# A change to a kernel

A Trainium2 kernel in raw Bass. Each change is traced through the code before it is run; then its result is given, and at the end why.

## The inputs

The reference program's inputs, by name, type and shape:

~~~text
x: float32 [64, 128, 256]
adj: int32 [128, 128]
L0_gnn_W: float32 [256, 128]
L0_gnn_a: float32 [2, 128, 1]
L0_ffn_Wq: float32 [256, 512]
L0_ffn_Wgate: float32 [256, 4]
L0_ffn_Wk: float32 [256, 512]
L0_ffn_Wv: float32 [256, 512]
L0_ffn_Wb: float32 [256, 8]
L0_ffn_Wa: float32 [256, 8]
L0_ffn_A_log: float32 [8]
L0_ffn_dt_bias: float32 [8]
L0_ffn_Wg: float32 [256, 512]
L0_ffn_o_norm_weight: float32 [64]
L0_ffn_Wo: float32 [512, 256]
L1_gnn_Wq: float32 [256, 256]
L1_gnn_bq: float32 [256]
L1_gnn_Wk: float32 [256, 256]
L1_gnn_bk: float32 [256]
L1_gnn_Wv: float32 [256, 256]
L1_gnn_bv: float32 [256]
L1_gnn_Wo: float32 [256, 256]
L1_gnn_bo: float32 [256]
L1_ffn_expert_sel: float32 [32, 256]
L1_ffn_keys: float32 [32, 256, 128]
L1_ffn_values: float32 [32, 128, 256]
~~~

## The kernel

This version passes the check below. Parts that the changes do not touch are left out, as marked.

~~~python
from contextlib import ExitStack
import numpy as np
import concourse.bass as bass
from concourse import mybir
ALU = mybir.AluOpType
ACT = mybir.ActivationFunctionType
AX = mybir.AxisListType
F32 = mybir.dt.float32
BF16 = mybir.dt.bfloat16
I32 = mybir.dt.int32
U32 = mybir.dt.uint32
P = 128
D = 256
F1 = 128
H = 8
DK = 64
# ... lines 17 to 33 left out
OFFD = BK * NB_ * (NB_ - 1) // 2
# ... lines 35 to 40 left out
class Count:
    def __init__(self, ctx, nc, name, per, unit=1, again=False):
        self.sem = ctx.enter_context(nc.semaphore(name))
        self.per, self.unit, self.first = per, unit, int(again)
    def at(self, turn, k):
        assert k or self.first or (isinstance(turn, int) and turn)
        return turn * (self.per * self.unit) + (k * self.unit + self.first)
def start_at_one(engine, counts):
    for count in counts:
# ... lines 50 to 53 left out
        self.count, self.engine, self.turn, self.k = count, engine, turn, 0
# ... lines 55 to 62 left out
def hold(engine):
    engine.nop(nofuse=True)
def constants(nc, ctx, dram):
    def sb(name, shape, dt=F32):
        return ctx.enter_context(nc.sbuf_tensor(name, shape, dt))
# ... lines 68 to 70 left out
        "before": sb("before", [P, P], BF16),
        "ones_bf": sb("ones_bf", [P, P], BF16),
        "ones": sb("ones", [P, P]),
        "after": sb("after", [P, P]),
# ... lines 75 to 96 left out
    made = c["made"] = ctx.enter_context(nc.semaphore("const_made"))
    zeroed = ctx.enter_context(nc.semaphore("const_zeroed"))
    params = ctx.enter_context(nc.semaphore("params_loaded"))
    steps = ctx.enter_context(nc.semaphore("const_steps"))
    acted = ctx.enter_context(nc.semaphore("const_exp"))
    reached = ctx.enter_context(nc.semaphore("const_reached"))
    with nc.Block() as block:
        @block.sync
        def _(sp):
# ... lines 106 to 110 left out
        def _(pool):
# ... lines 112 to 137 left out
        def _(act):
# ... lines 139 to 141 left out
        def _(dve):
# ... lines 143 to 174 left out
def phase_rows(nc, c, dram, NB):
# ... lines 176 to 178 left out
    def sb(name, shape, dt=F32):
        return ctx.enter_context(nc.sbuf_tensor(name, shape, dt))
    def count(name, per, unit=1, again=False):
        counts.append(Count(ctx, nc, "a_" + name, per, unit, again))
        return counts[-1]
    with ctx:
# ... lines 185 to 191 left out
        mv = sb("a_mv", [P, U, 2])
        var = sb("a_var", [P, U])
        rstd = sb("a_rstd", [P, U])
        xn = sb("a_xn", [P, U, D])
# ... lines 196 to 268 left out
        w_in = ctx.enter_context(nc.semaphore("a_w_in"))
        att_ready = ctx.enter_context(nc.semaphore("a_att_ready"))
# ... lines 271 to 273 left out
        rstd_ready = count("rstd_ready", 2)
# ... lines 275 to 322 left out
        with nc.Block() as block:
            @block.sync
            def _(sp):
# ... lines 326 to 397 left out
            def _(pe):
# ... lines 399 to 408 left out
                with pe.Fori(0, TURNS) as it:
# ... lines 410 to 497 left out
                    for u in range(U):
# ... lines 499 to 507 left out
                        for t in range(2):
                            prods = ps[:, u, 0:HG].rearrange("p g (t k a i) -> p t g k a i", t=2, k=NB_, a=2)
                            for k in range(NB_):
                                rows = slice(P * t + BK * k, P * t + BK * k + BK)
                                for q in range(HQ):
                                    for g in range(HG):
                                        h = HQ * g + q
                                        part = slice(DK * (h % 2), DK * (h % 2) + DK)
# ... lines 516 to 519 left out
            def _(act):
                a = nc.scalar
                with act.Fori(0, TURNS) as it:
# ... lines 523 to 540 left out
                    for n, bank in enumerate((1, 2, 0, 1)):
                        for u in range(U):
                            act.wait_ge(proj_ps.sem, proj_ps.at(it, n * U + u + 1))
                            a.activation(tanh[:, u, n], ps[:, u, bank], ACT.Tanh, scale=0.5).then_inc(tanh_ready.sem, 1)
# ... lines 545 to 549 left out
                    for at, (n, u) in enumerate(PERMUTED):
# ... lines 551 to 562 left out
                        if n < 2:
                            dst = vs[:, u, n]
                        elif n == 6:
                            dst = krow[:, u]
                        else:
                            which, half = (0, n - 2) if n < 4 else (1, n - 4)
                            dst = kqT[:, u, which, 2 * half:2 * half + 2]
                        a.activation(dst, ps[:, u, n % 3], ACT.Copy).then_inc(perm_sb.sem, 1)
# ... lines 571 to 586 left out
            def _(pool):
                g = nc.gpsimd
                def deviations(it, n):
                    pool.wait_ge(var_ready.sem, var_ready.at(it, n + 1))
                    g.tensor_tensor(rstd[:], var[:], c["minus_half"][:, 0:U], ALU.pow).then_inc(rstd_ready.sem, 1)
# ... lines 592 to 625 left out
            def _(dve):
# ... lines 627 to 634 left out
                def layernorm(src, it, n):
# ... lines 636 to 642 left out
                    v.tensor_scalar(var[:], mv[:, :, 1], LN_EPS, None, ALU.add).then_inc(var_ready.sem, 1)
                    dve.wait_ge(rstd_ready.sem, rstd_ready.at(it, n + 1))
                    if n == 0:
                        dve.wait_ge(x1nT_ps.sem, x1nT_ps.at(it, 0))
                    for u in range(U):
                        v.tensor_scalar(xn[:, u], src[:, u], mv[:, u, 0:1], rstd[:, u:u + 1],
                                        ALU.subtract, ALU.mult).then_inc(xn_ready.sem, 1)
# ... lines 650 to 654 left out
                def turn(it, following):
                    chain = Chain(dve_step, dve, it)
                    def project(first, last):
                        for n in range(first, last):
                            for u in range(U):
                                dve.wait_ge(tanh_ready.sem, tanh_ready.at(it, n * U + u + 1))
                                dst = (qk[:, u, 0], qk[:, u, 1], vv[:, u], gg[:, u])[n]
                                v.scalar_tensor_tensor(dst, tanh[:, u, n], 1.0, ps[:, u, (1, 2, 0, 1)[n]], ALU.add,
                                                       ALU.mult).then_inc(proj_sb.sem, 1)
# ... lines 664 to 687 left out
                    v.tensor_tensor(ez[:, :, 0:E0], sm_proj[:, :, 0:E0], lmax[:].unsqueeze(2).to_broadcast([P, U, E0]),
                                    ALU.subtract)
# ... lines 690 to 726 left out
                    project(0, 2)
# ... lines 728 to 742 left out
                    project(2, 4)
# ... lines 744 to 751 left out
                    chain.done(v.tensor_tensor(onehot[:], from_e[:, :, :, 0:E0], from_e[:, :, :, 1:E0 + 1], ALU.subtract))
# ... lines 753 to 767 left out
                    for u in range(U):
                        dve.wait_ge(decay_ready.sem, decay_ready.at(it, u + 1))
                        for n, dst in enumerate((acomp, pcomp)):
                            last = v.tensor_tensor(dst[:, u].rearrange("p g t k i -> p (g t k) i"),
# ... lines 772 to 779 left out
        with nc.Block() as block:
            @block.gpsimd
            def _(pool):
                for semaphore in [w_in, att_ready] + [each.sem for each in counts]:
                    pool.sem_clear(semaphore)
def phase_mix(nc, c, dram, NB):
    ctx = ExitStack()
    counts = []
    def sb(name, shape, dt=F32):
        return ctx.enter_context(nc.sbuf_tensor(name, shape, dt))
    def count(name, per, unit=1, again=False):
        counts.append(Count(ctx, nc, "c_" + name, per, unit, again))
        return counts[-1]
# ... lines 793 to 798 left out
    with ctx:
# ... lines 800 to 841 left out
        ps = ctx.enter_context(nc.psum_tensor("c_ps", [P, 8, 512], F32))
        pulled = ps[:, 0:HG, 0:NB_ * DK].rearrange("p g (k d) -> p k g d", d=DK)
        solved = ps[:, 2:2 + HG, 0:NB_ * DK].rearrange("p g (k d) -> p k g d", d=DK)
        FILL = 4
        w_in = ctx.enter_context(nc.semaphore("c_w_in"))
# ... lines 847 to 885 left out
        betas_loaded = ctx.enter_context(nc.semaphore("b_betas_loaded"))
        betas_ps = ctx.enter_context(nc.semaphore("b_betas_ps"))
        betas_sb = ctx.enter_context(nc.semaphore("b_betas_sb"))
        x_made = ctx.enter_context(nc.semaphore("b_x_made"))
# ... lines 890 to 900 left out
        def multiply_on(waits, engine, steps, lo, hi, prod, at, s):
# ... lines 902 to 906 left out
            row = x_of[:, s:s + 1, lo:hi, 0:cols].to_broadcast([P, rows, hi - lo, cols])
            waits.wait_ge(steps.sem, steps.at(at, 2 * (s % SET)))
            engine.tensor_tensor(p, factor, row, ALU.mult).then_inc(steps.sem, 1)
        def subtract_on(waits, engine, steps, lo, hi, prod, at, s):
# ... lines 911 to 916 left out
            engine.tensor_tensor(below, below, p, ALU.subtract).then_inc(steps.sem, 1)
        def key_part(q):
            return slice(DK * (q % 2), DK * (q % 2) + DK)
# ... lines 920 to 923 left out
        def block_cols(k):
            return slice(HK * k, HK * k + HK)
        def head_cols(k, g):
            return slice(HK * k + DK * g, HK * k + DK * g + DK)
# ... lines 928 to 944 left out
        def part(place, ahead):
# ... lines 946 to 950 left out
        with nc.Block() as block:
            @block.sync
            def _(sp):
# ... lines 954 to 977 left out
                def load_systems(g):
                    sp.dma_start(a_in[:], dram["acomp"][bass.ds(g * GROUP, GROUP)].rearrange("b p t h i -> p b (t h) i")).then_inc(a_loaded.sem, 16)
                def store_inverse(g):
                    sp.dma_start(dram["inv"][bass.ds(g * GROUP, GROUP)].rearrange("b p t h i -> p b (t h i)"),
                                 inv_out[:].rearrange("p (b s) i -> p b (s i)", b=GROUP)).then_inc(inv_stored.sem, 16)
                def turn(it, before, following, place):
# ... lines 984 to 994 left out
                    if part(place, IN) == GROUP - 1 and works(place, IN + 1):
# ... lines 996 to 998 left out
                    if following is not None:
                        if part(place, 1) == 0:
# ... lines 1001 to 1020 left out
                    if part(place, OUT) == GROUP - 1 and works(place, OUT):
# ... lines 1022 to 1047 left out
            def _(pe):
                mm, tr = nc.tensor.matmul, nc.tensor.transpose
                def products(it, t):
                    pe.wait_ge(kq_in[t].sem, kq_in[t].at(it, 1))
                    hold(pe)
                    for k in range(NB_ - 1):
                        at, n = off_at(k, k + 1), P - BK * (k + 1)
                        for q in range(HQ):
                            for g in range(HG):
                                dst = ps[quad(held(q, g)), FILL + 2 + g, 0:2 * OFFD].rearrange("p (a s) -> p a s", a=2)
                                last = mm(dst[:, :, at:at + n], kqT[key_part(q), t, 0, pair_of(q, g), BK * k:BK * k + BK],
# ... lines 1059 to 1075 left out
                def solve(it, t, k, src):
                    for q in range(HQ):
                        for g in range(HG):
                            last = mm(solved[quad(held(q, g)), k, g], inv[quad(q), t, NB_ * g + k], src[quad(q), DK * g:DK * g + DK],
# ... lines 1080 to 1111 left out
                def project(it):
                    pe.wait_ge(yT_ready.sem, yT_ready.at(it, 1))
                    for k in range(4):
                        last = mm(ps[:, FILL, 0:D], yT[:, k], wo[:, k], start=k == 0, stop=k == 3)
                    last.then_inc(out_ps.sem, 1)
# ... lines 1117 to 1176 left out
                def turn(it, before, following, entering, leaving):
# ... lines 1178 to 1224 left out
                    if before is not None:
                        project(before)
# ... lines 1227 to 1239 left out
                def tail(it):
# ... lines 1241 to 1250 left out
                    project(it)
# ... lines 1252 to 1265 left out
            def _(act):
# ... lines 1267 to 1282 left out
                def stage_systems(it, place):
                    act.wait_ge(a_loaded.sem, a_loaded.at(group(place, IN), 1))
                    act.wait_ge(sys_ps.sem, sys_ps.at(it + (IN - 1), 1))
                    now = slice(SET * part(place, IN), SET * part(place, IN) + SET)
                    a.activation(a_now[:], a_in[:].rearrange("p b s i -> p i (b s)")[:, now], ACT.Copy).then_inc(a_ready.sem, 1)
                def keep_inverse(at, bank, now, stored_before):
# ... lines 1289 to 1291 left out
                    rows = slice(SET * now, SET * now + SET)
# ... lines 1293 to 1298 left out
                def turn(it, before, following, place):
                    take(it, 0, 0)
                    if before is not None:
                        out_sb(before, 1)
                    take(it, 0, 1)
                    if before is not None:
                        rows0(before)
                    take(it, 0, 2)
                    if works(place, IN):
                        stage_systems(it, place)
                    take(it, 0, 3)
                    if before is not None:
                        squares(before)
                    act.wait_ge(state_ps.sem, state_ps.at(it, 1))
                    a.activation(state[:].rearrange("p x g d -> p (x g) d"), ps[:, 0:4, 0:DK], ACT.Copy).then_inc(state_ready.sem, 1)
                    take(it, 1, 0)
                    take(it, 1, 1)
                    if works(place, OUT):
                        keep_inverse(it + OUT, FILL + 3, part(place, OUT), group(place, OUT) if part(place, OUT) == 0 else None)
                    if before is not None:
                        y_sb(before)
                    take(it, 1, 2)
                    out_sb(it, 0)
                    take(it, 1, 3)
# ... lines 1323 to 1330 left out
            def _(pool):
# ... lines 1332 to 1352 left out
                def hand_back(at, now, of):
# ... lines 1354 to 1357 left out
                    rows = slice(SET * now, SET * now + SET)
                    scale = betas[:, bass.ds(of, 1)].rearrange("p a (k r) -> p (a r) k", k=NB_)[:, rows]
                    g.tensor_tensor(x_now[:].rearrange("p r (k c) -> p r k c", c=BK), x_of[:, rows],
                                    scale.unsqueeze(3).to_broadcast([P, SET, NB_, BK]), ALU.mult).then_inc(x_ready.sem, 1)
# ... lines 1362 to 1381 left out
                def second_half(it, place):
                    now = part(place, SOLVED)
                    for s in range(2 if now else 0, SET):
                        step(it + SOLVED, SET * now + s)
                def first_half(it, place):
                    now = part(place, SOLVED + 1)
# ... lines 1388 to 1392 left out
                def turn(it, before, following, place):
                    pool.wait_ge(krow_in.sem, krow_in.at(it, 2))
                    if before is not None:
                        pool.wait_ge(state_ps.sem, state_ps.at(before, 1))
                    g.tensor_tensor(krow_edge[:].rearrange("p (k h d) -> p k h d", k=NB_, d=DK), krow[:].rearrange("p (k h d) -> p k h d", k=NB_, d=DK),
                                    edge[:, 0:NB_ * HG].rearrange("p (k h) -> p k h", k=NB_).unsqueeze(3).to_broadcast([P, NB_, HG, DK]),
                                    ALU.mult).then_inc(krow_ready.sem, 1)
                    if works(place, SOLVED):
                        second_half(it, place)
                    if following is not None:
                        pool.wait_ge(q_ready[1].sem, q_ready[1].at(it, 1))
                        decays(following)
                    if before is not None:
                        norms(before)
                    if works(place, SOLVED):
                        hand_back(it + SOLVED, part(place, SOLVED), group(place, SOLVED))
                    if works(place, SOLVED + 1):
                        first_half(it, place)
# ... lines 1411 to 1415 left out
            def _(dve):
# ... lines 1417 to 1427 left out
                def remainder(it, t, k):
                    dve.wait_ge(rest_ps.sem, rest_ps.at(it, t * (NB_ - 1) + k))
                    src = base1 if t else vs[:, 0]
                    v.tensor_tensor(by_head(rest[:]), by_head(src[:, block_cols(k)]), pulled[:, k], ALU.subtract).then_inc(rest_ready.sem, 1)
# ... lines 1432 to 1440 left out
                def normed(it):
# ... lines 1442 to 1461 left out
                def enter(at, bank, now, of):
                    dve.wait_ge(sys_ps.sem, sys_ps.at(at, 1))
                    if not isinstance(at, int) or at >= GROUP:
# ... lines 1465 to 1467 left out
                    v.tensor_tensor(a_sys[:, SET * now:SET * now + SET].rearrange("p i k c -> p i (k c)"), ps[:, bank].rearrange("p (n s) -> p n s", n=SET),
                                    betas[:, bass.ds(of, 1)].to_broadcast([P, SET, P]), ALU.mult).then_inc(sys_sb.sem, 1)
# ... lines 1470 to 1486 left out
                def turn(it, before, following, place):
                    at, now, solving = it + SOLVED, part(place, SOLVED), works(place, SOLVED)
                    later, then, starting = it + (SOLVED + 1), part(place, SOLVED + 1), works(place, SOLVED + 1) and part(place, SOLVED + 1)
# ... lines 1490 to 1518 left out
                    v.tensor_tensor(base1[:], vs[:, 1], from0[:], ALU.subtract).then_inc(base1_ready.sem, 1)
# ... lines 1520 to 1524 left out
                    if before is not None:
                        normed(before)
                    dve.wait_ge(base1_ready.sem, base1_ready.at(it, 1))
                    remainder(it, 1, 1)
                    if works(place, IN):
                        enter(it + IN, FILL + 2, part(place, IN), group(place, IN))
# ... lines 1531 to 1546 left out
                def tail(it):
                    rows1(it)
                    means(it)
                    normed(it)
# ... lines 1551 to 1556 left out
def phase_experts(nc, c, dram, NB):
# ... lines 1558 to 1563 left out
    def count(name, per, unit=1, again=False):
        counts.append(Count(ctx, nc, "e_" + name, per, unit, again))
        return counts[-1]
    def sb_in(stack):
        return lambda name, shape, dt=F32: stack.enter_context(nc.sbuf_tensor(name, shape, dt))
    with ctx:
        sb = sb_in(ctx)
        acc = sb("e_acc", [P, NB, D])
# ... lines 1572 to 1580 left out
        values_in = ctx.enter_context(nc.semaphore("e_values_in"))
        xs_rows = dram["sorted_x"].rearrange("e r d -> (e r) d")
        ys_rows = dram["sorted_y"].rearrange("t p d -> (t p) d")
        with ExitStack() as attention:
            sb = sb_in(attention)
            wqkv = sb("d_wqkv", [P, 3, 2, D])
            wo = sb("d_wo", [P, 2, D])
            wsel = sb("d_wsel", [P, 2, E1])
            bqk = sb("d_bqk", [P, 2, 2])
            bv = sb("d_bv", [P, D])
            bo = sb("d_bo", [P, D])
            x = sb("d_x", [P, 2, D])
            stats = sb("d_stats", [P, 2, 6])
# ... lines 1594 to 1599 stand in the diff
            qkT = sb("d_qkT", [P, 2, 2, P])
            vals = sb("d_vals", [P, 2, D])
            probs = sb("d_probs", [P, 2, H, P])
            neg_max = sb("d_neg_max", [P, H])
            psum = sb("d_psum", [P, H])
# ... lines 1605 to 1617 left out
            ps = attention.enter_context(nc.psum_tensor("d_ps", [P, 8, 512], F32))
            BOTH, HEADS, OUT = 4, 5, 7
            w_in = attention.enter_context(nc.semaphore("d_w_in"))
            zeros_made = attention.enter_context(nc.semaphore("d_zeros_made"))
            cleared = attention.enter_context(nc.semaphore("d_cleared"))
# ... lines 1623 to 1629 stand in the diff
            v_ps = count("v_ps", 1)
            v_sb = count("v_sb", 1)
            qk_ps = count("qk_ps", 1)
            qk_sb = count("qk_sb", 1)
            s_ps = count("s_ps", 1)
# ... lines 1635 to 1642 left out
            aoT_sb = count("aoT_sb", 1)
            out_ps = count("out_ps", 1)
            out_added = count("out_added", 1)
            sel_ps = count("sel_ps", 1)
            sig_ready = count("sig_ready", 1)
# ... lines 1648 to 1660 stand in the diff
                PAIRS = (NB - 5) // 2
                for s in range(-3, 2):
                    turn(s, s % 2)
                def steady(engine):
                    with engine.Fori(0, PAIRS) as pair:
                        for parity in range(2):
                            turn(pair * 2 + (2 + parity), parity)
# ... lines 1668 to 1673 left out
            with nc.Block() as block:
                @block.sync
                def _(sp):
                    start_at_one(sp, counts)
                    def turn(it):
                        for n in range(2):
                            if not isinstance(it, int):
                                sp.wait_ge(normed.sem, normed.at(it * 2 + (n - 2), 1))
                                sp.wait_ge(residual_ready.sem, residual_ready.at(it * 2 + (n - 2), 1))
                                hold(sp)
                            sp.dma_start(x[:, n], dram["x2"][it * 2 + n]).then_inc(x_in[n].sem, 16)
                        if isinstance(it, int):
                            load_weights()
                            sp.wait_ge(zeros_made, 1)
                            sp.dma_start(dram["sorted_x"][:, 0:P].rearrange("e p d -> p e d"),
                                         zeros[:].unsqueeze(1).to_broadcast([P, E1, D])).then_inc(cleared, 16)
                        sp.dma_start(keys[:, :, bass.ds(it, 1)], dram["L1_ffn_keys"][bass.ds(it, 1)].rearrange("n (k p) f -> p k n f", p=P)).then_inc(values_in, 16)
                        sp.dma_start(values[:, bass.ds(it, 1)], dram["L1_ffn_values"][bass.ds(it, 1)].rearrange("n p f -> p n f")).then_inc(values_in, 16)
# ... lines 1692 to 1707 left out
                def _(pe):
                    mm, tr = nc.tensor.matmul, nc.tensor.transpose
                    pe.wait_ge(w_in, 16 * 9)
                    def score(s):
                        pe.wait_ge(qk_sb.sem, qk_sb.at(s, 1))
                        pe.wait_ge(v_sb.sem, v_sb.at(s, 1))
                        for h in range(H):
                            part = slice(D1 * (h % 4), D1 * (h % 4) + D1)
                            at = P * (h // 4)
                            last = mm(ps[:, h % 4, at:at + P], qkT[part, 0, h // 4], qkT[part, 1, h // 4], start=True, stop=True)
# ... lines 1718 to 1724 left out
                    def turn_rows(s, parity):
                        pe.wait_ge(normed.sem, normed.at(s + 2, 1))
                        for n, (here, rows) in enumerate(((has(s, -1), x3n[:, 1 - parity]), (has(s, 2), xn[:]))):
# ... lines 1728 to 1731 left out
                    def weigh(s, side):
                        pe.wait_ge(probsT_sb.sem, probsT_sb.at(s, 2))
                        for h in range(H):
                            part = slice(D1 * (h % 4), D1 * (h % 4) + D1)
                            last = mm(ps[part, OUT, P * (h // 4):P * (h // 4) + P], vals[:, side, D1 * h:D1 * h + D1], probsT[:, h],
# ... lines 1737 to 1742 left out
                    def project_values(s):
                        for k in range(2):
                            last = mm(ps[:, 1, D:2 * D], bothT[:, 1, k], wqkv[:, 2, k], start=k == 0, stop=k == 1)
                        last.then_inc(v_ps.sem, 1)
# ... lines 1747 to 1751 left out
                    def project(s):
                        for n in range(2):
                            for m in range(2):
                                for k in range(2):
                                    at = 2 * P * n + P * m
                                    last = mm(ps[:, BOTH, at:at + P], wqkv[:, n, k, P * m:P * m + P], bothT[:, 1, k],
                                              start=k == 0, stop=k == 1)
                        last.then_inc(qk_ps.sem, 1)
                    def ranks(s):
                        pe.wait_ge(picked_ready.sem, picked_ready.at(s, 1))
                        if has(s, 1):
# ... lines 1763 to 1766 left out
                    def turn(s, parity):
                        if has(s, 1):
                            score(s + 1)
                        if has(s, 0):
                            turn_probs(s, parity)
                        if has(s, -1) or has(s, 2):
                            turn_rows(s, parity)
                        if has(s, 0):
                            if has(s, -2):
                                pe.wait_ge(settled.sem, settled.at(s - 2, 1))
                            weigh(s, parity)
                        if has(s, -1) or has(s, 2):
                            pe.wait_ge(both_sb.sem, both_sb.at(s + 2, 1))
                        if has(s, 1):
                            pe.wait_ge(masked.sem, masked.at(s + 1, 1))
# ... lines 1782 to 1792 stand in the diff
                @block.scalar
                def _(act):
                    a = nc.scalar
                    act.wait_ge(w_in, 16 * 9)
                    def exponentials(s, side, heads):
                        for h in heads:
# ... lines 1799 to 1805 stand in the diff
                                a.activation(probsT[:, 4 * half:4 * half + 4], ps[:, HEADS + half], ACT.Copy).then_inc(probsT_sb.sem, 1)
                        here = [n for n, ahead in enumerate((-1, 2)) if has(s, ahead)]
                        if here:
                            part = slice(here[0], here[-1] + 1)
                            act.wait_ge(both_ps.sem, both_ps.at(s + 2, 1))
                            a.activation(bothT[:, part], ps[:, BOTH, D * here[0]:D * here[-1] + D], ACT.Copy).then_inc(both_sb.sem, 1)
                        if has(s, 1):
                            act.wait_ge(s_ready.sem, s_ready.at(s + 1, 1))
                            exponentials(s + 1, 1 - parity, range(2))
                        if has(s, 0):
                            act.wait_ge(pv_ps.sem, pv_ps.at(s, 1))
                            a.activation(aoT[:], ps[:, OUT, 0:D], ACT.Copy).then_inc(aoT_sb.sem, 1)
                        if has(s, -1):
                            act.wait_ge(sel_ps.sem, sel_ps.at(s - 1, 1))
                            a.activation(sig_e[:], ps[:, 3, D:D + E1], ACT.Exp, scale=-1.0).then_inc(sig_ready.sem, 1)
                        if has(s, 1):
                            exponentials(s + 1, 1 - parity, range(2, H)).then_inc(exp_ready.sem, 1)
                        if has(s, 2):
                            act.wait_ge(qk_ps.sem, qk_ps.at(s + 2, 1))
                            for n in range(2):
                                for m in range(2):
                                    at = 2 * P * n + P * m
                                    last = a.activation(qkT[:, n, m], ps[:, BOTH, at:at + P], ACT.Identity, bias=bqk[:, n, m:m + 1])
# ... lines 1829 to 1831 left out
                def _(pool):
                    g = nc.gpsimd
                    g.memset(zeros[:], 0.0).then_inc(zeros_made, 1)
                    def scatter(s, side):
                        pool.wait_ge(settled.sem, settled.at(s, 1))
# ... lines 1837 to 1850 stand in the diff
                            heads = slice(4 * half, 4 * half + 4)
                            g.tensor_tensor(probs[:, side, heads], probs[:, side, heads], prec[:, heads].unsqueeze(2).to_broadcast([P, 4, P]),
                                            ALU.mult).then_inc(probs_ready.sem, 1)
                    def turn(s, parity):
                        if has(s, -2):
# ... lines 1856 to 1869 stand in the diff
                    def settle(s, side):
                        dve.wait_ge(ranks_ps.sem, ranks_ps.at(s, 1))
                        steps = Chain(settle_step, dve, s)
                        steps.done(v.tensor_tensor(row_e[:], ps[:, OUT, 0:E1], taken[:], ALU.add))
                        v.tensor_tensor(taken[:], ps[:, OUT, E1:2 * E1], taken[:], ALU.add)
                        steps.done(v.tensor_tensor(onehot[:], onehot[:], row_e[:].unsqueeze(1).to_broadcast([P, 2, E1]), ALU.mult))
                        steps.done(v.tensor_reduce(row_f[:], onehot[:], AX.X, ALU.add))
                        hold(dve)
                        v.tensor_copy(row_x[:, bass.ds(s, 1)].rearrange("p b n -> p (b n)"), row_f[:])
                        v.tensor_copy(row_now[:, side], row_f[:]).then_inc(settled.sem, 1)
                        steps.close()
                    def mask_scores(s, side):
                        dve.wait_ge(s_ps.sem, s_ps.at(s, 1))
                        for r in range(4):
                            last = v.scalar_tensor_tensor(probs[:, side, r:H:4], ps[:, r, 0:2 * P].rearrange("p (h k) -> p h k", h=2),
                                                          SCALE, c["adj_off"][:].unsqueeze(1).to_broadcast([P, 2, P]), ALU.mult, ALU.add)
                        last.then_inc(masked.sem, 1)
                        dve.wait_ge(masked.sem, masked.at(s, 1))
                        v.tensor_reduce(neg_max[:], probs[:, side], AX.X, ALU.max, negate=True).then_inc(s_ready.sem, 1)
                    def add_bias(s, side):
                        dve.wait_ge(v_ps.sem, v_ps.at(s, 1))
                        v.tensor_tensor(vals[:, side], ps[:, 1, D:2 * D], bv[:], ALU.add).then_inc(v_sb.sem, 1)
                    def route(s):
                        steps = Chain(route_step, dve, s)
                        dve.wait_ge(sig_ready.sem, sig_ready.at(s, 1))
                        steps.done(v.tensor_scalar(sig_d[:], sig_e[:], 1.0, None, ALU.add))
                        steps.done(v.reciprocal(sig[:], sig_d[:]))
                        carry(nc, c)
                        steps.done(v.max(top[:], sig[:]))
                        carry(nc, c)
                        steps.done(v.max_index(top_i[:], top[:], sig[:]))
                        hold(dve)
                        v.tensor_copy(weights[:, bass.ds(s, 1)].rearrange("p a c -> p (a c)"), top[:, 0:2])
                        v.tensor_copy(chosen[:, bass.ds(s, 1)].rearrange("p a c -> p (a c)"), top_i[:, 0:2])
                        steps.done(v.tensor_copy(row_f[:], top_i[:, 0:2]))
                        steps.done(v.tensor_tensor(onehot[:], c["row0"][:, 0:E1].unsqueeze(1).to_broadcast([P, 2, E1]),
                                                   row_f[:].unsqueeze(2).to_broadcast([P, 2, E1]), ALU.is_equal))
                        v.tensor_tensor(picked[:], onehot[:, 0], onehot[:, 1], ALU.add).then_inc(picked_ready.sem, 1)
                        steps.close()
                    def row(s):
                        return acc[:, bass.ds(s, 1)].rearrange("p a d -> p (a d)")
                    def add_residual(s):
                        dve.wait_ge(residual_ready.sem, residual_ready.at(s, 1))
                        dve.wait_ge(out_ps.sem, out_ps.at(s, 1))
                        hold(dve)
                        v.tensor_tensor(row(s), ps[:, OUT, D:2 * D], row(s), ALU.add).then_inc(out_added.sem, 1)
# ... lines 1916 to 1965 stand in the diff
                    v.tensor_tensor(earlier[:], numbers.unsqueeze(2).to_broadcast([P, E1, E1]), numbers.unsqueeze(1).to_broadcast([P, E1, E1]), ALU.is_gt)
                    dve.wait_ge(w_in, 16 * 9)
                    run(dve, turn)
        sb = sb_in(ctx)
        SLOTS = 4
        SIDES = 2
        STEP = SLOTS * SIDES
        SHIFTED = 4
        ps = ctx.enter_context(nc.psum_tensor("e_ps", [P, SIDES, 4, 512], F32))
# ... lines 1975 to 1992 left out
        with nc.Block() as block:
            @block.tensor
            def _(pe):
# ... lines 1996 to 2001 left out
            def _(dve):
# ... lines 2003 to 2008 left out
                steps.done(v.tensor_tensor(held_by[:], taken[:], home[:], ALU.subtract))
# ... lines 2010 to 2018 left out
                steps.done(v.tensor_tensor(row_at[:], slot, for_slots(start[:]), ALU.subtract))
                v.tensor_tensor(is_in[:], is_in[:], past[:], ALU.subtract)
# ... lines 2021 to 2025 left out
                v.scalar_tensor_tensor(shifts[:, 0], start[:], float(P), home[:], ALU.mult, ALU.subtract)
# ... lines 2027 to 2029 left out
                steps.done(v.scalar_tensor_tensor(shifts[:, 2], tiles[:], float(P), shifts[:, 2], ALU.mult, ALU.subtract))
# ... lines 2031 to 2034 left out
        sb = sb_in(ctx)
# ... lines 2036 to 2043 left out
        shift = sb("e_shift", [P, 3, 2 * SHIFTED])
# ... lines 2045 to 2065 left out
        with nc.Block() as block:
            @block.sync
            def _(sp):
                start_at_one(sp, expert_counts)
                def rows_at(it):
                    _, first = nc.values_load_multi_w_load_instructions(
                        tile_at[0:1, 0, bass.ds(it * STEP, STEP)], engines=[sp.engine], min_val=0, max_val=E1 * ROWS - P,
                        skip_runtime_bounds_check_because="a tile starts among an expert's rows")
                    return first
                def load(it):
                    first = rows_at(it)
                    for side in range(SIDES):
                        if not isinstance(it, int):
                            sp.wait_ge(xT_ps.sem, xT_ps.at(it - 1, side + 1))
                            hold(sp)
                        for q in range(SLOTS):
                            sp.dma_start(tile_x[:, side, q], xs_rows[bass.ds(first[side * SLOTS + q], P)]).then_inc(tiles_in[side].sem, 16)
                def turn(it, following):
                    if following is not None:
                        load(following)
                    for side in range(SIDES):
                        sp.wait_ge(y_sb[side].sem, y_sb[side].at(it, 1))
                        hold(sp)
                        sp.dma_start(dram["sorted_y"][bass.ds(it * STEP + side * SLOTS, SLOTS)].rearrange("q p d -> p q d"),
                                     tile_y[:, side]).then_inc(y_out[side].sem, 16)
# ... lines 2091 to 2094 left out
                with sp.Fori(0, SORT_TURNS) as it:
                    for side in range(SIDES):
                        sp.wait_ge(added.sem, added.at(it, side + 1))
                        hold(sp)
                        b = bass.ds(it * STEP + side * SLOTS, SLOTS)
                        sp.dma_start(dram["out"][b].rearrange("b p d -> p b d"), acc[:, b]).then_inc(stored.sem, 16)
                sp.wait_ge(stored.sem, stored.at(SORT_TURNS, 0))
            @block.tensor
            def _(pe):
                mm, tr = nc.tensor.matmul, nc.tensor.transpose
                pe.wait_ge(values_in, 16 * 2 * E1)
                with pe.Fori(0, TILE_TURNS) as it:
                    _, expert = nc.values_load_multi_w_load_instructions(
                        tile_at[0:1, 1, bass.ds(it * STEP, STEP)], engines=[pe.engine], min_val=0, max_val=E1 - 1,
# ... lines 2109 to 2117 left out
                    for side in range(SIDES):
                        pe.wait_ge(xT_sb.sem, xT_sb.at(it, side + 1))
                        for q in range(SLOTS):
                            e = expert[side * SLOTS + q]
                            for k in range(2):
                                last = mm(ps[:, side, 2, H1 * q:H1 * q + H1], tile_xT[:, side, q, k],
                                          keys[:, k, bass.ds(e, 1)].rearrange("p a f -> p (a f)"), start=k == 0, stop=k == 1)
# ... lines 2125 to 2130 left out
                    for side in range(SIDES):
                        pe.wait_ge(hiddenT_sb.sem, hiddenT_sb.at(it, side + 1))
                        for q in range(SLOTS):
                            e = expert[side * SLOTS + q]
                            last = mm(ps[:, side, q // 2, D * (q % 2):D * (q % 2) + D], hiddenT[:, side, q],
                                      values[:, bass.ds(e, 1)].rearrange("p a f -> p (a f)"), start=True, stop=True)
                        last.then_inc(y_ps.sem, 1)
            @block.scalar
            def _(act):
# ... lines 2140 to 2148 left out
            def _(pool):
# ... lines 2150 to 2152 left out
                with pool.Fori(0, SORT_TURNS) as it:
                    for side in range(SIDES):
                        pool.wait_ge(addressed.sem, addressed.at(it, side + 1))
                        hold(pool)
                        for q in range(SLOTS):
                            for n in range(2):
                                g.indirect_dma_start(got[n][:, side, q], None, ys_rows,
                                                     bass.IndirectOffsetOnAxis(ap=now[:, side, q, n:n + 1], axis=0)).then_inc(gathered[side].sem, 16)
            @block.vector
            def _(dve):
# ... lines 2163 to 2172 left out
                def rows_in_tiles(it):
                    steps = Chain(shift_step, dve, it)
                    b = bass.ds(it * SHIFTED, SHIFTED)
# ... lines 2176 to 2180 left out
                    steps.done(v.tensor_reduce(shift[:].rearrange("p s t -> p (s t)"), looked[:].rearrange("p s t e -> p (s t) e"), AX.X, ALU.add))
                    v.tensor_tensor(row_y[:], x_at, shift[:, 0], ALU.add)
                    steps.done(v.tensor_tensor(shift[:, 1], x_at, shift[:, 1], ALU.is_ge))
                    steps.done(v.tensor_tensor(shift[:, 2], shift[:, 2], shift[:, 1], ALU.mult))
                    steps.done(v.tensor_tensor(row_of[:, b].rearrange("p b n -> p (b n)"), row_y[:], shift[:, 2], ALU.add))
# ... lines 2186 to 2193 left out
                def address(it, side):
                    v.tensor_copy(now[:, side], row_of[:, bass.ds(it * STEP + side * SLOTS, SLOTS)]).then_inc(addressed.sem, 1)
                def add(it, side, following):
                    dve.wait_ge(gathered[side].sem, gathered[side].at(it, 2 * SLOTS))
                    for n, semaphore in enumerate((half_added, added)):
                        for q in range(SLOTS):
                            b = bass.ds(it * STEP + side * SLOTS + q, 1)
                            y = acc[:, b].rearrange("p a d -> p (a d)")
                            w = weights[:, b, n:n + 1].rearrange("p a c -> p (a c)")
                            last = v.scalar_tensor_tensor(y, got[n][:, side, q], w, y, ALU.mult, ALU.add)
                        last.then_inc(semaphore.sem, 1)
# ... lines 2205 to 2217 left out
def program(nc, ins, out, upto="E"):
    dram = dict(ins)
    NB = ins["x"].shape[0]
# ... lines 2221 to 2261 left out
~~~

## The check

Each version is built for the chip and then run in the instruction-level simulator with its race detector on. The run must end, and the outputs must be finite and agree with the reference within bounds. A version can fail by a data race, a semaphore race, a deadlock, NaN or inf, wrong values, a read of memory that it has not written, or a refusal by the build. The simulator fills memory that was never written with NaN and refuses most reads of bytes that still belong to an earlier tile. The race detector takes semaphore waits and drains, with what follows from them, as order. Queue order serves between TensorE's matmuls and transposes, except in the row-tile case below; on another engine it does not order a compute instruction's write after an earlier compute instruction's read, whatever the distance. It also counts as data races, when nothing orders them, two engines on one PSUM bank and 32-partition quadrant, reads included; two matmuls from different row tiles of one tiling mode into one bank and quadrant; and two Pool instructions in which different Q7 cores both read or both write the same 16 partitions, the cores being counted from each operand's start partition. A wait on an engine's compute instruction covers its earlier compute instructions. Most reads of SBUF or PSUM bytes last written under another tensor's name are refused, padding included.

## Change 1, to the kernel above

~~~diff
--- before.py
+++ after.py
@@ -1594,6 +1594,7 @@
             mv = sb("d_mv", [P, 2, 2])
             var = sb("d_var", [P, 2])
             rstd = sb("d_rstd", [P, 2])
+            shift = sb("d_shift", [P, 2])
             xn = sb("d_xn", [P, D])
             x3n = sb("d_x3n", [P, 2, D])
             bothT = sb("d_bothT", [P, 2, 2, P])
@@ -1623,7 +1624,8 @@
             x_in = [count("x%d_in" % n, 1, 16) for n in range(2)]
             residual_ready = count("residual_ready", 1)
             var_ready = count("var_ready", 1)
-            rstd_ready = count("rstd_ready", 1)
+            mean_ready = count("mean_ready", 1)
+            rstd_ready = count("rstd_ready", 2)
             normed = count("normed", 1)
             both_ps = count("both_ps", 1)
             both_sb = count("both_sb", 1)
@@ -1648,13 +1650,15 @@
             picked_ready = count("picked_ready", 1)
             ranks_ps = count("ranks_ps", 1)
             settled = count("settled", 1)
-            scattered = count("scattered", 2, 16)
+            scattered = [attention.enter_context(nc.semaphore("d_scattered%d" % n)) for n in range(2)]
             stats_step = count("stats_step", 1)
             mean_step = count("mean_step", 1)
             route_step = count("route_step", ROUTE_STEPS)
             settle_step = count("settle_step", SETTLE_STEPS)
             def has(s, ahead):
                 return not isinstance(s, int) or 0 <= s + ahead < NB
+            def scattered_of(s, side):
+                return s * 16 + (32 - 16 * side)
             def loads_of(s, ahead, side):
                 return s * 8 + (8 * ahead - 8 * side + 16)
             def pipeline(turn):
@@ -1782,11 +1786,11 @@
                         if has(s, -1):
                             select(s - 1)
                         if has(s, 2):
-                            project_values(s + 2)
+                            project(s + 2)
                         if has(s, 0):
                             project_out(s)
                         if has(s, 2):
-                            project(s + 2)
+                            project_values(s + 2)
                         if has(s, -1):
                             ranks(s - 1)
                     run(pe, turn)
@@ -1799,7 +1803,22 @@
                             last = a.activation(probs[:, side, h], probs[:, side, h], ACT.Exp, bias=neg_max[:, h:h + 1],
                                                 accum_out=psum[:, h:h + 1])
                         return last
+                    def normalize(s, parity):
+                        act.wait_ge(rstd_ready.sem, rstd_ready.at(s + 3, 2))
+                        if has(s, 0) and has(s, -2):
+                            act.wait_ge(scattered[parity], scattered_of(s - 2, parity))
+                        both = []
+                        if has(s, 3):
+                            both.append((1, x[:, 1 - parity], xn[:]))
+                        if has(s, 0):
+                            both.append((0, acc[:, bass.ds(s, 1)].rearrange("p a d -> p (a d)"), x3n[:, parity]))
+                        hold(act)
+                        for n, src, dst in both:
+                            last = a.activation(dst, src, ACT.Identity, bias=shift[:, n:n + 1], scale=rstd[:, n:n + 1])
+                        last.then_inc(normed.sem, 1)
                     def turn(s, parity):
+                        if has(s, -1) or has(s, 2):
+                            normalize(s - 1, 1 - parity)
                         if has(s, 0):
                             for half in range(2):
                                 act.wait_ge(probsT_ps.sem, probsT_ps.at(s, half + 1))
@@ -1837,14 +1856,19 @@
                         hold(pool)
                         for n in range(2):
                             g.indirect_dma_start(xs_rows, bass.IndirectOffsetOnAxis(ap=row_now[:, side, n:n + 1], axis=0),
-                                                 x3n[:, side], None).then_inc(scattered.sem, 16)
+                                                 x3n[:, side], None).then_inc(scattered[side], 16)
                     def residual(s, side):
                         pool.wait_ge(x_in[side].sem, loads_of(s, 0, side))
                         hold(pool)
                         g.tensor_tensor(acc[:, bass.ds(s, 1)].rearrange("p a d -> p (a d)"), x[:, side], bo[:], ALU.add).then_inc(residual_ready.sem, 1)
                     def deviations(s, part):
+                        if not isinstance(s, int) or s > -3:
+                            pool.wait_ge(normed.sem, normed.at(s + 2, 1))
                         pool.wait_ge(var_ready.sem, var_ready.at(s + 3, 1))
                         g.tensor_tensor(rstd[:, part], var[:, part], c["minus_half"][:, part], ALU.pow).then_inc(rstd_ready.sem, 1)
+                        pool.wait_ge(rstd_ready.sem, rstd_ready.at(s + 3, 1))
+                        pool.wait_ge(mean_ready.sem, mean_ready.at(s + 3, 1))
+                        g.tensor_tensor(shift[:, part], mv[:, part, 0], rstd[:, part], ALU.mult).then_inc(rstd_ready.sem, 1)
                     def divide(s, side):
                         pool.wait_ge(prec_ready.sem, prec_ready.at(s, 1))
                         for half in range(2):
@@ -1856,14 +1880,15 @@
                             scatter(s - 2, parity)
                         if has(s, 3):
                             residual(s + 3, 1 - parity)
+                        if has(s, 1):
+                            divide(s + 1, 1 - parity)
                         if has(s, 0) or has(s, 3):
                             deviations(s, slice(0 if has(s, 0) else 1, 2 if has(s, 3) else 1))
-                        if has(s, 1):
-                            divide(s + 1, 1 - parity)
                     pool.wait_ge(cleared, 16)
                     pool.wait_ge(w_in, 16 * 9)
                     run(pool, turn)
-                    pool.wait_ge(scattered.sem, scattered.at(NB, 0))
+                    for side in range(2):
+                        pool.wait_ge(scattered[side], 16 * NB)
                 @block.vector
                 def _(dve):
                     v = nc.vector
@@ -1916,50 +1941,46 @@
                     def reciprocals(s):
                         dve.wait_ge(exp_ready.sem, exp_ready.at(s, 1))
                         v.reciprocal(prec[:], psum[:]).then_inc(prec_ready.sem, 1)
-                    def layernorms(s, parity):
+                    def moments(s, parity):
                         both = []
                         if has(s, 3):
-                            both.append((1, x[:, 1 - parity], xn[:]))
+                            both.append((1, x[:, 1 - parity]))
                         if has(s, 0):
-                            both.append((0, row(s), x3n[:, parity]))
+                            both.append((0, row(s)))
                         if has(s, 3):
                             dve.wait_ge(x_in[1 - parity].sem, loads_of(s, 3, 1 - parity))
                         if has(s, 0):
                             dve.wait_ge(out_added.sem, out_added.at(s, 1))
                         hold(dve)
-                        for n, src, dst in both:
+                        for n, src in both:
                             last = v.bn_stats(stats[:, n], src)
                         last.then_inc(stats_step.sem, 1)
                         dve.wait_ge(stats_step.sem, stats_step.at(s + 3, 1))
+                        if not isinstance(s, int) or s > -3:
+                            dve.wait_ge(rstd_ready.sem, rstd_ready.at(s + 2, 2))
                         carry(nc, c)
-                        for n, src, dst in both:
+                        for n, src in both:
                             last = v.bn_aggr(mv[:, n], stats[:, n])
                         last.then_inc(mean_step.sem, 1)
                         dve.wait_ge(mean_step.sem, mean_step.at(s + 3, 1))
-                        part = slice(min(n for n, _, _ in both), max(n for n, _, _ in both) + 1)
+                        part = slice(min(n for n, _ in both), max(n for n, _ in both) + 1)
                         v.tensor_scalar(var[:, part], mv[:, part, 1], LN_EPS, None, ALU.add).then_inc(var_ready.sem, 1)
+                        v.tensor_scalar(mv[:, part, 0], mv[:, part, 0], -1.0, None, ALU.mult).then_inc(mean_ready.sem, 1)
+                    def turn(s, parity):
+                        if has(s, 1):
+                            mask_scores(s + 1, 1 - parity)
+                        if has(s, -2):
+                            settle(s - 2, parity)
+                        if has(s, -1):
+                            route(s - 1)
                         if has(s, 1):
                             reciprocals(s + 1)
-                        dve.wait_ge(rstd_ready.sem, rstd_ready.at(s + 3, 1))
-                        if has(s, 0) and has(s, -2):
-                            dve.wait_ge(scattered.sem, scattered.at(s - 2, 2))
-                        hold(dve)
-                        for n, src, dst in both:
-                            last = v.tensor_scalar(dst, src, mv[:, n, 0:1], rstd[:, n:n + 1], ALU.subtract, ALU.mult)
-                        last.then_inc(normed.sem, 1)
-                    def turn(s, parity):
-                        if has(s, -2):
-                            settle(s - 2, parity)
-                        if has(s, 1):
-                            mask_scores(s + 1, 1 - parity)
-                        if has(s, 2):
-                            add_bias(s + 2, parity)
-                        if has(s, -1):
-                            route(s - 1)
                         if has(s, 0):
                             add_residual(s)
                         if has(s, 0) or has(s, 3):
-                            layernorms(s, parity)
+                            moments(s, parity)
+                        if has(s, 2):
+                            add_bias(s + 2, parity)
                     numbers = c["row0"][:, 0:E1]
                     v.tensor_scalar(taken[:], numbers, float(ROWS), None, ALU.mult)
                     v.tensor_scalar(home[:], numbers, float(ROWS), None, ALU.mult)
~~~

### Trace

1. The hunks in order.
   - `d_shift` [P,2] fp32 is added.
   - `mean_ready` is added, and `rstd_ready` goes to two steps a turn.
   - `scattered` becomes two raw semaphores, with thresholds from `scattered_of`.
   - On PE, `project` (bank 4) and `project_values` (bank 1, columns 256 to 511) trade places around `project_out` (bank 7).
   - ACT gains `normalize(s - 1, 1 - parity)` at the head of its turn. It writes `xn` and `x3n` and increments `normed`.
   - Pool increments `scattered[side]`. `deviations` also makes `shift` and waits on `normed`. `divide` moves ahead of it. The final waits become two.
   - DVE's `layernorms` becomes `moments`, with an in-place negation of `mv[:, part, 0]`. It loses its waits on `rstd_ready.at(s + 3, 1)` and `scattered`. Its turn order is now mask, settle, route, reciprocals, add_residual, moments, add_bias.

2. Indices of `normed`. ACT turn -3 has neither has(-3,-1) nor has(-3,2), so nothing is issued. Turn -2 (parity 0) calls `normalize(-3, 1)`, which waits `rstd_ready` >= 2 and reads `x[:, 0]` and column 1 of `shift` and `rstd`. Pool at s=-3 wrote exactly `slice(1, 2)`. `normed` becomes 1, and PE turn -2 waits `normed.at(0, 1)` = 1. A middle turn s=10 runs `normalize(9, 1)`: `rstd_ready` >= 26, `x[:, 0]` (block 12, even), `x3n[:, 1]` (block 9). PE turn 10 waits 13, the 13th increment. Turn NB runs `normalize(NB-1)` with n=0 only, where Pool wrote `slice(0, 1)`. Counts and first writes agree.

3. Arithmetic. `shift` = (-mean)·rstd, and ACT gives x·rstd + shift, which equals (x-mean)·rstd. The Trainium skill (ScalarE) gives `func(scale*in+bias)` and allows per-partition pointers for both. All operands are fp32 in SBUF. The Pool product reads SBUF only. Values are right up to rounding.

4. Can `mv`, `var`, `rstd` or `shift` be overwritten early?
   - DVE waits `mean_step` before it negates the mean, and the var read uses the other column, so those bytes are disjoint.
   - The next turn's `bn_aggr` waits `rstd_ready.at(s + 2, 2)`. That is the prior turn's shift, which itself waited on `mean_ready` and `var_ready`.
   - Pool rewrites `rstd` and `shift` only after `normed.at(s + 2, 1)`, ACT's previous normalization.
   - Pool's own read of `rstd` follows its wait on `rstd_ready.at(s + 3, 1)`, the completion of the Pool instruction that wrote it.
   - At s=-3 both guards are skipped and nothing precedes.

5. `scattered` counts. Each scatter adds 32 to its side. Block 0 gives side 0 = 32, and `scattered_of(0, 0)` = 32. Block 1 gives side 1 = 32, and 16+32-16 = 32. Block 9 is the fifth on side 1: 160, and 144+16 = 160. The final `16 * NB` needs an even NB. The sorting phase takes tiles by `STEP` = 8, and NB is `ins["x"].shape[0]` = 64, so that holds with no rows left over. Could the next scatter on a side mix into a wait? Block s+2 on that side is scattered only after its `x3n` was normalized, and that normalization waited for block s. Adjacent blocks may now be in flight together, but on separate semaphores, as the skill wants.

6. Do adjacent scatters race in `sorted_x`? They were ordered through DVE and now need not be. Inside one scatter the n=0 and n=1 DMAs already target `xs_rows` with no wait between them, and ranks give distinct rows. The new overlap is of the same kind, on distinct rows. Pool waits both sides before the block ends, ahead of expert reads.

7. `row_now[:, side]` lost DVE's scattered wait. `settle(s-2)` rewrites what scatter(s-4) reads. It waits `ranks_ps(s-2)`, made in PE turn s-1 after that turn's `normed` wait. That value comes from `normalize(s-2)`, which waited for scattered(s-4). The last case, s=NB+1, goes through `normalize(NB-1)`. This closes.

8. `xn` and `x3n` against PE. `normalize` in ACT turn s+1 overwrites `xn`, read by PE's transposes in turn s, and ACT waited `both_ps.at(s + 2, 1)` in turn s. For `x3n` the same wait is a turn older. `x[:, n]` is reloaded after `normed.at(b-2, 1)`, still the read of block b-2. DVE's stats precede that through `var_ready`, and Pool's residual has its own wait.

9. PSUM after the PE swap.
   - Bank 4: `project` follows the `both_sb` wait. ACT's read of the result is finished by `qk_sb`, which the next turn's `score` waits for.
   - Bank 1: `project_values` follows `masked.at(s + 1, 1)`, and the next `score` waits `v_sb`.
   - Bank 7: `add_residual(0)` reads while PE may go on to `weigh(1)`. PE turn 1 waits `normed`, which follows `out_added(0)` through moments and Pool. Whether `ranks` waits for `out_added` stands in omitted lines, untouched by the diff; DVE still adds the residual before moments.
   - `vals[:, parity]` is rewritten after `v_ps`, issued behind `weigh(s)`, its last reader.

10. DVE reordering against the attention buffers. Mask first writes `neg_max`; ACT's reads of it were covered by `exp_ready` in the previous turn's reciprocals. `probs` of that side was last read by PE's transposes in turn s-1, before the `score(s + 1)` whose `s_ps` is awaited. `prec` is rewritten after `exp_ready(s+1)`. On ACT that follows the probsT copies of block s, which need Pool's divide(s) if `turn_probs` waits `probs_ready` (omitted lines). `psum` is rewritten by ACT after the next `s_ready`, later on DVE than the reciprocals. `row_f`, read by settle and written by route, keeps its order: settled → weigh → `pv_ps` → ACT → `sig_ready`. At turn NB that path is absent, but settle and route follow each other as before. What `Chain.close` adds there is omitted.

11. Is there a waiting cycle? ACT turn s opens on Pool's deviations(s-1). That needs `normed` from the head of ACT turn s-1, divide(s) from exponentials in ACT turn s-1, and `var_ready` from DVE turn s-1. The latter needs `project_out(s-1)`, fed by `aoT` in ACT turn s-1. All are earlier. Within turn s: PE scores, DVE masks, then settles, and PE weighs. ACT makes `aoT` and `sig_e`, DVE routes. PE runs `project_out`, DVE adds the residual. `project_values` feeds `add_bias`, and ranks comes last on PE. `score` in turn s+1 waits the `add_bias` that ends DVE turn s, which waits nothing from turn s+1. The graph has no loop.

12. Semaphore life. `d_scattered0/1` leave the `counts` list and close with `attention`, as `d_w_in` and `d_cleared` do; those also end nonzero with no clear printed after the block. No clearing line for this phase is printed, and whether a dirty reuse can occur is not shown. The Python name `shift` is rebound to `e_shift` later, but the attention blocks have been emitted by then. Growth is 8 bytes a partition before padding.

13. Weighing. No printed line gives a fault. The riskiest access is ACT's write of `x3n[:, parity]` under the scatter's DMA read, closed by `act.wait_ge(scattered[parity], scattered_of(s - 2, parity))`. Next is `row_now`, closed through `normed` and `ranks_ps`. Residual doubt lies in the raw semaphores' lifetime and the omitted waits. The forecast is a pass.

Verdict before the run: it passes the check (chance of passing: 84 in 100).

### Result

The version passed the check.

## Why change 1 passed

A near version failed with a semaphore race:

~~~text
SemaphoreRace: Pool (I-13818) increments semaphore 155:e_scattered from 32 to 48 and is not ordered after Activation (I-13559)'s wait for it >= 32, which can be met by Pool (I-13776) (incremented it to 16), Pool (I-13779) (incremented it to 32) and also by Pool (I-13779) (incremented it to 32) and this update: on hardware the wait may pass after either.
~~~

From that version to this one:

~~~diff
--- before.py
+++ after.py
@@ -1651,5 +1651,5 @@
             ranks_ps = count("ranks_ps", 1)
             settled = count("settled", 1)
-            scattered = count("scattered", 2, 16)
+            scattered = [attention.enter_context(nc.semaphore("d_scattered%d" % n)) for n in range(2)]
             stats_step = count("stats_step", 1)
             mean_step = count("mean_step", 1)
@@ -1658,4 +1658,6 @@
             def has(s, ahead):
                 return not isinstance(s, int) or 0 <= s + ahead < NB
+            def scattered_of(s, side):
+                return s * 16 + (32 - 16 * side)
             def loads_of(s, ahead, side):
                 return s * 8 + (8 * ahead - 8 * side + 16)
@@ -1805,5 +1807,5 @@
                         act.wait_ge(rstd_ready.sem, rstd_ready.at(s + 3, 2))
                         if has(s, 0) and has(s, -2):
-                            act.wait_ge(scattered.sem, scattered.at(s - 2, 2))
+                            act.wait_ge(scattered[parity], scattered_of(s - 2, parity))
                         both = []
                         if has(s, 3):
@@ -1855,5 +1857,5 @@
                         for n in range(2):
                             g.indirect_dma_start(xs_rows, bass.IndirectOffsetOnAxis(ap=row_now[:, side, n:n + 1], axis=0),
-                                                 x3n[:, side], None).then_inc(scattered.sem, 16)
+                                                 x3n[:, side], None).then_inc(scattered[side], 16)
                     def residual(s, side):
                         pool.wait_ge(x_in[side].sem, loads_of(s, 0, side))
@@ -1886,5 +1888,6 @@
                     pool.wait_ge(w_in, 16 * 9)
                     run(pool, turn)
-                    pool.wait_ge(scattered.sem, scattered.at(NB, 0))
+                    for side in range(2):
+                        pool.wait_ge(scattered[side], 16 * NB)
                 @block.vector
                 def _(dve):
~~~

The easiest break is ACT's wait for a scatter before it overwrites `x3n`. In the near version `act.wait_ge(scattered.sem, scattered.at(s - 2, 2))` asks for 32 for block 0, in `normalize(2)`.

The next increment, Pool I-13818 from 32 to 48, is block 1's first scatter, since each block adds 32. Besides Pool's own earlier work, it needs only `settled` of block 1, which rests on `ranks` in PE turn 2, before ACT's wait in turn 3. Nothing orders it after that wait. The old DVE wait on `scattered.at(s - 2, 2)` stood ahead of the next `settle` on the same engine, and so protected the single count.

Here blocks 0 and 1 use different semaphores: `.then_inc(scattered[side], 16)` and `act.wait_ge(scattered[parity], scattered_of(s - 2, parity))`. The next increment of side 0 is block 2's. It follows `settled`, `ranks_ps` of block 2 and PE turn 3's wait `normed.at(s + 2, 1)`, which `normalize(2)` raises only after its scatter wait. The threshold is 0 + 32 = 32.

The rule that a wait must not be fillable by an unordered later increment comes from the message. The Trainium skill on DMA gives the chip's reason: two DMAs in flight on one semaphore can fill each other's count, so each in-flight slot needs its own.

The trace in hindsight. The forecast was right. Step 5 decided it: "Block s+2 on that side is scattered only after its `x3n` was normalized, and that normalization waited for block s" closes the very race of the near version, and step 7 gives the full chain through `normed` and `ranks_ps`. The recounts hold: 26 and 13 at s=10, 160 for block 9, `16 * NB` a side for even NB.

Step 13 ranked the `x3n` write first rather than the increment order, though the same line closes both. Steps 9 and 10 lean partly on left-out lines (`ranks`, `turn_probs`, `Chain.close`), and step 5 on the value of NB. The pass settles these for the checker at this NB only; the chip was not run.

To carry over. When a wait on a DMA completion count moves to another engine, check that the next DMA's increment is still ordered after that wait. If two DMAs can now be in flight, give each buffer side its own semaphore, recount its thresholds, and trace the next increment on that side back to the wait.
